# A change to a kernel

A Trainium2 kernel in Tile. Each change is traced through the code before it is run; then its result is given, and at the end why.

## The inputs

From the reference program:

~~~python
kernel_name = 'mk_seq_preln_d2_jaxref_r4_2d83eb'
~~~

The reference program's inputs, by name, type and shape:

~~~text
L0_attn_x: float32 [2, 1024, 512]
L0_attn_Wq: float32 [16, 512, 32]
L0_attn_bq: float32 [16, 32]
L0_attn_Wk: float32 [16, 512, 32]
L0_attn_bk: float32 [16, 32]
L0_attn_Wv: float32 [16, 512, 32]
L0_attn_bv: float32 [16, 32]
L0_attn_Wo: float32 [512, 512]
L0_attn_bo: float32 [512]
L0_ffn_gate_w: float32 [32, 512]
L0_ffn_w_gate_proj: float32 [32, 192, 512]
L0_ffn_w_up_proj: float32 [32, 192, 512]
L0_ffn_w_down_proj: float32 [32, 512, 192]
L1_attn_w_in: float32 [2048, 512]
L1_attn_w_param: float32 [2064, 512]
L1_attn_w_out: float32 [512, 1024]
L1_ffn_lut: float32 [16]
L1_ffn_gate_idx: int32 [1376, 512]
L1_ffn_up_idx: int32 [1376, 512]
L1_ffn_down_idx: int32 [512, 1376]
~~~

## The kernel

This version passes the check below. Parts that the changes do not touch are left out, as marked.

~~~python
from contextlib import ExitStack
from itertools import chain, islice
import concourse.bass as bass
import concourse.tile as tile
from concourse import mybir
from concourse._compat import with_exitstack
F32 = mybir.dt.float32
I32 = mybir.dt.int32
U32 = mybir.dt.uint32
BF16 = mybir.dt.bfloat16
AF = mybir.ActivationFunctionType
ALU = mybir.AluOpType
AX = mybir.AxisListType
PSUM = bass.MemoryType.PSUM
DRAM = bass.MemoryType.DRAM
P = 128
B, T, D = 2, 1024, 512
NT = B * T
NBLK = NT // P
NCC = D // P
LN_EPS = 1e-5
F32_MIN = -3.4028234663852886e38
H, DH = 16, 32
NG = H // 4
TBLK = T // P
E, I, TOPK = 32, 192, 8
NPAIR = E // 2
NHC = 2 * I // P
TT = 512
# ... lines 30 to 36 left out
NCH = 8
ST = 128
NST = T // ST
NSEQ = ST // 64
# ... lines 41 to 44 left out
def _norms(nc, g, x_sb, blocks):
    n = len(blocks)
    mv = g["small"].tile([P, n, 2], F32, tag="ln_mv", name="ln_mv")
    for i, blk in enumerate(blocks):
        stats = g["small"].tile([P, 6], F32, tag="ln_st", name="ln_st")
        nc.vector.bn_stats(stats, x_sb[:, blk, :])
        nc.vector.bn_aggr(mv[:, i, :], stats)
    rstd = g["small"].tile([P, n], F32, tag="ln_rs", name="ln_rs")
    nc.scalar.activation(rstd, mv[:, :, 1], AF.Sqrt, bias=g["eps"])
    nc.vector.reciprocal(rstd, rstd)
    return mv, rstd
def _normed(nc, x_sb, i, blk, norms, pool, row):
    mv, rstd = norms
    xn = pool.tile([P, row[1]], F32, tag=row[0], name="ln_xn")[:, :D]
    nc.vector.tensor_scalar(
        xn, x_sb[:, blk, :], mv[:, i, 0:1], rstd[:, i : i + 1], ALU.subtract, ALU.mult
    )
    return xn
def _turn(nc, g, xn, blk, xnT, psum, tag):
    pt = psum.tile([P, NCC, P], F32, tag=tag, name="ln_pt")
    for cc in range(NCC):
        nc.tensor.transpose(pt[:, cc, :], xn[:, cc * P : (cc + 1) * P], g["ident"])
    nc.scalar.copy(xnT[:, :, blk * P : (blk + 1) * P], pt)
def _layer_norm(nc, g, x_sb, blocks, xnT, pool, psum, tag):
    norms = _norms(nc, g, x_sb, blocks)
    for i, blk in enumerate(blocks):
        xn = _normed(nc, x_sb, i, blk, norms, pool, ("ln_xn", D))
        _turn(nc, g, xn, blk, xnT, psum, tag)
class _Router:
    def __init__(self, tc, g, x_sb, a, pool, rows, acc, left, ready):
        nc = tc.nc
# ... lines 76 to 82 stand in the diff
        self.ones = pool.tile([P, P], F32, tag="ones", name="ones")
        nc.gpsimd.memset(self.ones, 1.0)
        self.before = pool.tile([P, P], F32, tag="before", name="before")
        nc.gpsimd.affine_select(
            self.before, self.ones, pattern=[[1, P]], compare_op=ALU.is_gt, fill=0.0, base=0,
            channel_multiplier=-1,
        )
        self.number = pool.tile([P, NBLK], I32, tag="number", name="number")
        nc.gpsimd.iota(self.number, pattern=[[P, NBLK]], base=0, channel_multiplier=1)
        self.spare = pool.tile([P, NBLK, TOPK], I32, tag="spare", name="spare")
        nc.gpsimd.iota(
            self.spare, pattern=[[P * TOPK, NBLK], [P, TOPK]], base=1 + E * CAP,
            channel_multiplier=1,
        )
        self.first = pool.tile([P, E], I32, tag="first", name="first")
        nc.gpsimd.iota(self.first, pattern=[[CAP, E]], base=1, channel_multiplier=0)
    def count(self, more):
        s = self.pool.tile([P, E], F32, tag="earlier", name="earlier", bufs=3)
        if self.earlier is None:
            self.tc.nc.vector.tensor_copy(s, more)
        else:
            self.tc.nc.vector.tensor_tensor(s, self.earlier, more, ALU.add)
        self.earlier = s
    def route(self, blocks, wk, row_of, bank):
        tc, g, x_sb = self.tc, self.g, self.x_sb
        nc = tc.nc
        n = len(blocks)
        b0 = blocks[0]
# ... lines 111 to 114 left out
        mv, rstd = _norms(nc, g, x_sb, blocks)
        yield
        xr = []
        logits = wk.tile([P, n, E], F32, tag="logits", name="logits")
        for i, blk in enumerate(blocks):
            row = row_of(blk)
            xr.append(row)
            nc.vector.tensor_scalar(
                row[:, :D], x_sb[:, blk, :], mv[:, i, 0:1], rstd[:, i : i + 1],
                ALU.subtract, ALU.mult,
            )
            nc.gpsimd.tensor_copy(row[:, D : D + 1], self.number[:, blk : blk + 1])
        yield
        xT = []
        for row in xr:
            pt = bank("t", [P, NCC, P])
            for cc in range(NCC):
                nc.tensor.transpose(pt[:, cc, :], row[:, cc * P : (cc + 1) * P], g["ident"])
            xT.append(wk.tile([P, NCC, P], F32, tag="rt_xT", name="rt_xT", bufs=n))
            nc.scalar.copy(xT[-1], pt)
            yield
# ... lines 136 to 153 left out
        yield
        pp = bank("p", [P, n, E])
        for i in range(n):
            more = self.earlier is not None
            nc.tensor.matmul(
                pp[:, i, :], lhsT=self.before, rhs=chosen[:, i, :], start=True, stop=not more
            )
            if more:
                nc.tensor.matmul(
                    pp[:, i, :], lhsT=self.ones, rhs=self.earlier, start=False, stop=True
# ... lines 164 to 166 left out
        nc.vector.scalar_tensor_tensor(valid, pp, float(CAP), chosen, ALU.is_lt, ALU.mult)
        key = wk.tile([P, n, E], F32, tag="key", name="key")
        nc.vector.tensor_tensor(
            key, pp, self.first.unsqueeze(1).to_broadcast([P, n, E]), ALU.add
        )
        nc.vector.tensor_tensor(key, key, valid, ALU.mult)
        slot = wk.tile([P, n, TOPK], F32, tag="slot", name="slot")
# ... lines 174 to 177 left out
        nc.vector.scalar_tensor_tensor(
            none, slot, 0.0, self.spare[:, b0 : b0 + n, :], ALU.is_equal, ALU.mult
        )
        nc.vector.tensor_tensor(idx, slot, none, ALU.add)
# ... lines 182 to 186 left out
        nc.vector.tensor_tensor(ex, ex, chosen, ALU.mult)
        den = wk.tile([P, n], F32, tag="den", name="den")
        nc.vector.tensor_reduce(den, ex, AX.X, ALU.add)
        nc.vector.reciprocal(den, den)
        for i in range(n):
            nc.vector.tensor_scalar(
                xr[i][:, D + 1 :], ex[:, i, :], den[:, i : i + 1], None, ALU.mult
            )
        yield
        nc.vector.tensor_tensor(chosen, chosen, valid, ALU.subtract)
        miss = wk.tile([P, n, E], F32, tag="miss", name="miss")
        for i in range(n):
            nc.vector.tensor_tensor(miss[:, i, :], chosen[:, i, :], xr[i][:, D + 1 :], ALU.mult)
        nc.sync.dma_start(
            out=self.left[b0 * P : (b0 + n) * P, :].rearrange("(n p) e -> p n e", p=P), in_=miss
        )
        return blocks, xr, idx
    def send(self, routed, places):
        tc = self.tc
        blocks, xr, idx = routed
        for k in places:
            for i, blk in enumerate(blocks):
                t = tc.nc.gpsimd.indirect_dma_start(
                    out=self.rows[:, :],
                    out_offset=bass.IndirectOffsetOnAxis(ap=idx[:, i, k : k + 1], axis=0),
                    in_=xr[i], in_offset=None,
                )
                tc.declare_no_dep(t.ins, group="sent", reason="distinct slots")
# ... lines 215 to 220 stand in the diff
        nc = self.tc.nc
        total = bank("p", [P, E])
        nc.tensor.matmul(total, lhsT=self.ones, rhs=self.earlier, start=True, stop=True)
        most = self.pool.tile([P, 1], F32, tag="most", name="most")
        nc.vector.tensor_reduce(most, total, AX.X, ALU.max)
        nc.vector.tensor_scalar(self.over, most, float(CAP), None, ALU.is_gt)
def _after(tc, later, earlier, kind=mybir.DependencyClass.Sync):
    tc.add_manual_dep(
        later.ins, earlier.ins.name, mybir.DependencyInfo(kind, mybir.DependencyReason.DATA)
    )
def _attention(tc, g, x_sb, a, router):
    nc = tc.nc
    rows, acc, ready = router.rows, router.acc, router.ready
    with ExitStack() as ctx:
        wp = ctx.enter_context(tc.tile_pool(name="at_w", bufs=1))
        ps_f = ctx.enter_context(tc.tile_pool(name="at_ps_f", bufs=2, space=PSUM))
# ... lines 237 to 241 left out
        rp = inner.enter_context(tc.tile_pool(name="at_row", bufs=4))
        ps_s = inner.enter_context(tc.tile_pool(name="at_ps_s", bufs=4, space=PSUM))
        ps_y = inner.enter_context(tc.tile_pool(name="at_ps_y", bufs=2, space=PSUM))
        def load_x(blocks):
            for blk in blocks:
                nc.sync.dma_start(
                    out=x_sb[:, blk, :], in_=a["x"][blk * P : (blk + 1) * P, :]
                )
        w = {}
        def load_w(n, tag):
            w[n] = wp.tile([P, NCC, D], F32, tag=tag, name=n)
            nc.sync.dma_start(out=w[n], in_=a[n])
        load_x(range(TBLK // 2))
        load_w("wq", "wq")
        load_w("wk", "wk")
        load_x(range(TBLK // 2, TBLK))
        load_w("wv", "wvo")
        load_x(range(TBLK, NBLK))
        cmask = wp.tile([P, P], F32, tag="cmask", name="cmask")
# ... lines 261 to 266 stand in the diff
        blank = rp.tile([P, ROW], F32, tag="row", name="blank")
        nc.gpsimd.memset(blank, 0.0)
        nob = wp.tile([P, 1], I32, tag="nob", name="nob")
        nc.gpsimd.iota(nob, pattern=[[0, 1]], base=NT, channel_multiplier=1)
        nc.gpsimd.tensor_copy(blank[:, D : D + 1], nob)
        def clear():
            for n in range(E * CAPB):
                yield rows[1 + n * P : 1 + (n + 1) * P, :], blank
            for n in range(NBLK + 1):
                yield acc[1][n * P : (n + 1) * P, :], blank[:, :D]
            yield acc[0][NT : NT + P, :], blank[:, :D]
        clearing = clear()
        def clear_some(n, after):
            for dst, src in islice(clearing, n):
                t = nc.sync.dma_start(out=dst, in_=src)
                _after(tc, t, after)
                if src is blank:
                    ready.append(t)
# ... lines 285 to 288 left out
        v = kv.tile([P, TBLK, H // 2, 3, DH], F32, tag="v", name="v")
        nc.gpsimd.memset(v[:, :, :, 1, :], 1.0)
        nc.gpsimd.memset(nm, 0.0)
        for i in range(2):
            for r in (DH, 3 * DH):
                nc.gpsimd.tensor_copy(
                    ka[i][r : r + DH],
                    g["ident"][r : r + DH, r : r + 2].unsqueeze(2).to_broadcast([DH, 2, T]),
                )
        def normalise(b):
            for grp in range(TBLK // 4):
                blocks = range(b * TBLK + grp * 4, b * TBLK + grp * 4 + 4)
                norms = _norms(nc, g, x_sb, blocks)
                yield
                before = None
                for i, blk in enumerate(blocks):
                    xn = _normed(nc, x_sb, i, blk, norms, rp, ("row", ROW))
                    if before:
                        _turn(nc, g, *before, xnT, ps_f, "f")
                    before = xn, blk % TBLK
                    nc.gpsimd.tensor_tensor(
                        x_sb[:, blk, :], x_sb[:, blk, :], bvo[:, 1, :], ALU.add
                    )
                    yield
                _turn(nc, g, *before, xnT, ps_f, "f")
                yield
        def project_v(b):
            for sb in range(TBLK):
                pv = ps_f.tile([P, D], F32, tag="f", name="pv")
# ... lines 318 to 325 left out
                nc.vector.tensor_tensor(
                    v[:, sb, :, 0:3:2, :],
                    pv.rearrange("p (h k d) -> p h k d", k=2, d=DH),
                    bvo[:, 0, :].rearrange("p (h k d) -> p h k d", k=2, d=DH),
                    ALU.add,
                )
                yield
        def project_qk(i):
            b, gi = divmod(i, NG)
            q, k = qa[i % 2], ka[i % 2]
            for r in (DH, 3 * DH):
                nc.gpsimd.memset(q[r : r + DH], 0.0)
            for hf in range(2):
                tok = slice(hf * 512, (hf + 1) * 512)
                for s, (dst, wn) in enumerate(((q, "wq"), (k, "wk"))):
                    pq = ps_f.tile([P, 512], F32, tag="f", name="pq")
                    for cc in range(NCC):
                        nc.tensor.matmul(
                            pq,
                            lhsT=w[wn][:, cc, gi * P : (gi + 1) * P],
                            rhs=xnT[:, cc, hf * 512 : (hf + 1) * 512],
                            start=cc == 0,
                            stop=cc == NCC - 1,
                        )
# ... lines 350 to 377 stand in the diff
                [P, TBLK, 2, 2, 4], F32, tag="mx", name="mx", bufs=2
            )
            nc.gpsimd.memset(mx, F32_MIN)
            piece = {}
            for unit in units:
                sp = [psum.tile([P, 512], F32, tag=tag, name="sp") for _ in range(2)]
                at = []
                c0 = 0
                for tb, pr, k0, k1 in unit:
                    c1 = c0 + (k1 - k0) * P
                    at.append((c0, c1))
                    for hh in range(2):
                        half = slice(hh * 64, hh * 64 + 64)
                        nc.tensor.matmul(
                            sp[hh][:, c0:c1],
                            lhsT=q[half, pr, tb * P : (tb + 1) * P],
                            rhs=k[half, pr, k0 * P : k1 * P],
# ... lines 395 to 398 left out
                for hh in range(2):
                    for (tb, pr, k0, k1), (c0, c1) in zip(unit, at):
                        m = mx[:, tb, pr, hh]
                        if k1 == tb + 1:
                            c1 -= P
                            junk = wk.tile([P, P], F32, tag="junk", name="junk", bufs=1)
                            nc.vector.tensor_tensor_reduce(
                                out=junk, in0=sp[hh][:, c1 : c1 + P], in1=cmask,
                                scale=1.0, scalar=F32_MIN, op0=ALU.add, op1=ALU.max,
                                accum_out=m[:, 3:4],
                            )
                        if c1 > c0:
                            n = piece[tb, pr, hh] = piece.get((tb, pr, hh), -1) + 1
                            nc.vector.tensor_reduce(
                                m[:, n : n + 1], sp[hh][:, c0:c1], AX.X, ALU.max
                            )
                yield
        def fold(i, hf):
            q = qa[i % 2]
            t0 = hf * 4
            nc.vector.tensor_reduce(
                nm.rearrange("p t (h c) -> p t h c", h=2)
# ... lines 421 to 427 stand in the diff
                nc.scalar.copy(
                    q[r : r + DH, :, t0 * P : (t0 + 4) * P],
                    pt[r : r + DH].rearrange("p t c -> p (t c)")
                    .unsqueeze(1).to_broadcast([DH, 2, 512]),
# ... lines 432 to 441 stand in the diff
            inv = dr.tile([4, 512], F32, tag="inv", name="inv")
            raw = wk.tile([P, 2, 512], F32, tag="raw", name="raw", bufs=1)
            for pr in range(2):
                nc.scalar.copy(raw[:, pr, :], y[pr])
                for hh in range(2):
                    j, r = 2 * pr + hh, (DH, 64)[hh]
                    nc.sync.dma_start(out=sums[j : j + 1, :], in_=raw[r : r + 1, pr, :])
            sm = g["small"].tile([P, 16], F32, tag="sm", name="sm", bufs=2)
            nc.sync.dma_start(out=sm, in_=sums.rearrange("j (c f) -> (j c) f", f=16))
            yield
            nc.vector.reciprocal(sm, sm)
            nc.sync.dma_start(out=inv.rearrange("j (c f) -> (j c) f", f=16), in_=sm)
            rb = wk.tile([P, 2, 512], F32, tag="rb", name="rb", bufs=1)
            for j in range(4):
                r = (0, 96)[j % 2]
                nc.sync.dma_start(
                    out=rb[r : r + DH, j // 2, :], in_=inv[j].partition_broadcast(DH)
                )
            yield
            for j in range(4):
                r = (0, 96)[j % 2]
                nc.vector.tensor_tensor(
                    yT[0][j * DH : (j + 1) * DH, gi, qt * 512 : (qt + 1) * 512],
                    raw[r : r + DH, j // 2, :], rb[r : r + DH, j // 2, :], ALU.mult,
                )
        def scores(i, qt, kb):
            q, k = qa[i % 2], ka[i % 2]
            c0 = max(0, kb - 4 * qt) * P
            ps = []
            for j in range(4):
                half = slice((j % 2) * 64, (j % 2) * 64 + 64)
                st = ps_s.tile([P, 512], F32, tag="s", name="st")
                nc.tensor.matmul(
                    st[:, c0:],
                    lhsT=k[half, j // 2, kb * P : (kb + 1) * P],
                    rhs=q[half, j // 2, qt * 512 + c0 : (qt + 1) * 512],
                    start=True,
                    stop=True,
                )
                n = turn[0] % 12
                turn[0] += 1
                if n < TBLK:
                    pT = router.pool.tile([P, ROW], F32, tag=f"row{n}", name="pT")[:, :512]
                else:
                    pT = pp.tile([P, 512], F32, tag=f"p{n}", name="pT")
# ... lines 487 to 499 stand in the diff
                half = slice((j % 2) * 64, (j % 2) * 64 + 64)
                nc.tensor.matmul(
                    y[j // 2][half, c0:],
                    lhsT=v[:, kb, h // 2, h % 2 : h % 2 + 2, :].rearrange("p k d -> p (k d)"),
                    rhs=ps[j][:, c0:],
                    start=kb == 0,
# ... lines 506 to 513 stand in the diff
                for cc in range(NCC):
                    nc.tensor.matmul(
                        po, lhsT=y[:, cc, tb * P : (tb + 1) * P], rhs=w["wo"][:, cc, :],
                        start=cc == 0, stop=cc == NCC - 1,
                    )
                blk = b * TBLK + tb
                nc.vector.tensor_tensor(x_sb[:, blk, :], x_sb[:, blk, :], po, ALU.add)
                yield
        def run(steps):
# ... lines 523 to 535 stand in the diff
            def sending():
                for _ in range(TBLK // 2):
# ... lines 538 to 543 stand in the diff
            psum = ctx.enter_context(tc.tile_pool(name="rt_ps", bufs=2, space=PSUM))
            def bank(tag, shape):
                return psum.tile(shape, F32, tag=tag, name="rt_" + tag)
            def row_of(blk):
                return router.pool.tile(
                    [P, ROW], F32, tag=f"row{blk % TBLK}", name="row"
                )
            out = project_out(1, y)
            routed, routing = [], iter(())
            for grp in range(2):
                for _ in range(4):
                    next(out)
                    routed += advance(routing)
                    routed += advance(routing)
                while len(routed) < grp:
                    routed += advance(routing)
                if grp:
                    run(router.send(routed[0], range(4)))
                blocks = range(TBLK + grp * 4, TBLK + grp * 4 + 4)
                routing = router.route(blocks, sk, row_of, bank)
            run(out)
            while len(routed) < 2:
                routed += advance(routing)
            run(router.send(routed[1], range(4)))
            for r in routed:
                run(router.send(r, range(4, TOPK)))
            router.finish(bank)
        def advance(routing):
            try:
                next(routing)
            except StopIteration as end:
                return [end.value] if end.value else []
            return []
        def first_groups():
            norm, first = normalise(0), project_qk(0)
            for _ in range(6):
                next(norm)
            for _ in range(2):
                next(first)
                for _ in range(2):
                    next(norm)
            run(norm)
            run(first)
            other = chain(project_v(0), project_qk(1))
# ... lines 588 to 596 stand in the diff
            if gi == 0:
                yT[0] = wp.tile([P, NG, T], F32, tag="yT", name="yT")
            follows = i + 1 < ngr
            more = maxima(i + 1, ps_f, "f") if follows else iter(())
            y = None
            blocks = [(qt, kb) for qt in range(2) for kb in range(4 * qt + 4)]
            made = []
            def one(n):
                nonlocal y
                qt, kb = blocks[n]
                if kb == 0:
# ... lines 608 to 622 stand in the diff
                    run(project_v(b))
# ... lines 624 to 670 stand in the diff
def _look_up(tc, g, a, pool, lut, ffn_w):
    nc = tc.nc
    half = FI // 2
    pieces = []
    for src, dst in (("gidx", "wg"), ("uidx", "wu")):
        for cc in range(NCC):
            for hf in range(2):
                cols = slice(hf * half, (hf + 1) * half)
                pieces.append((P, half, a[src][:, cc, cols], ffn_w[dst][:, cc, cols]))
    for fc in range(NFC - 1):
        pieces.append((P, D, a["didx"][:, fc, :], ffn_w["wd"][:, fc, :]))
    pieces.append((FTAIL, D, a["didx_tail"], ffn_w["wd_tail"]))
    for n, width, src, dst in pieces:
# ... lines 684 to 688 left out
        for k in range(NLUT):
            if k == 0:
                nc.vector.tensor_scalar(
                    acc, short, float(k), lut[:n, k : k + 1], ALU.is_equal, ALU.mult
                )
            else:
                hit = pool.tile([P, half], BF16, tag="hit", name="hit", bufs=2)[:n, :width]
                nc.vector.tensor_scalar(hit, short, float(k), None, ALU.is_equal)
                nc.vector.scalar_tensor_tensor(
                    acc, hit, lut[:n, k : k + 1], acc, ALU.mult, ALU.add
# ... lines 699 to 701 left out
            yield
# ... lines 703 to 726 left out
def _sparse_experts(tc, g, a, router, ffn_w, load, loaded, fetch):
    nc = tc.nc
    rows, acc = router.rows, router.acc
    HB = P // 2
    HALF = CAP // 2
    with ExitStack() as ctx:
        def pool(name, bufs, space=None):
            kw = {} if space is None else {"space": space}
            return ctx.enter_context(
                tc.tile_pool(name=name, bufs=bufs, reuse_waits="tile", **kw)
# ... lines 737 to 745 left out
        def load_rows(e):
# ... lines 747 to 751 left out
            needed = [s for sent in router.sent for s in chain(*sent[: E - e])]
            for s in needed:
                _after(tc, got, s)
            tc.declare_no_dep(
                got.ins, group="sent", keep=[s.ins for s in needed],
# ... lines 757 to 759 left out
        def transpose(xg, t):
            xgT, tok, rw = t
            nc.vector.tensor_copy(tok, xg[:, :, D])
            yield
            for j in range(CAPB):
                pt = ps_t.tile([P, NCC, P], F32, tag="t", name="xg_ps")
                for cc in range(NCC):
                    nc.tensor.transpose(pt[:, cc, :], xg[:, j, cc * P : (cc + 1) * P], g["ident"])
                nc.scalar.copy(xgT[:, :, j * P : (j + 1) * P], pt)
                yield
        def gates(e, xgT, wgu, hT, hU):
            for m, h in ((0, 0), (1, 0), (0, 1), (1, 1), (2, 0), (2, 1)):
# ... lines 772 to 781 left out
                elif m == 1:
                    nc.vector.tensor_tensor(hT[:, cols], s, pg, ALU.mult)
                else:
                    s = wk.tile([P, HALF], F32, tag="s", name="s", bufs=3)
                    nc.scalar.activation(s[HB:], pg[:HB], AF.Silu)
                    for r, c0, c1 in ((0, 0, SPLIT), (HB, SPLIT, CAP)):
                        c0, c1 = max(c0, h * HALF), min(c1, (h + 1) * HALF)
                        if c0 < c1:
                            o = c0 - (SPLIT if r else 0)
                            i = slice(c0 - h * HALF, c1 - h * HALF)
                            nc.vector.tensor_tensor(
                                hU[r : r + HB, o : o + c1 - c0], s[HB:, i], pg[HB:, i], ALU.mult
# ... lines 794 to 796 left out
                yield
        turn = [0]
        def down(hT, hU, wd, tok, rw):
            for pair in ((0, 3), (1, 4), (2,)):
                po = [ps_o.tile([P, D], F32, tag="o", name="po") for _ in pair]
# ... lines 802 to 813 left out
                for o, j in zip(po, pair):
                    y = wk.tile([P, D], F32, tag="y", name="y", bufs=6)
                    nc.scalar.activation(y, o, AF.Copy, scale=rw[:, j : j + 1])
                    nc.gpsimd.indirect_dma_start(
                        out=acc[turn[0] % 2][:, :],
                        out_offset=bass.IndirectOffsetOnAxis(ap=tok[:, j : j + 1], axis=0),
                        in_=y, in_offset=None, compute_op=ALU.add,
                    )
                    turn[0] += 1
                yield
# ... lines 824 to 832 left out
        for _ in transpose(came[0], t):
            pass
        before = iter(())
        for n, e in enumerate(order):
# ... lines 837 to 840 left out
            turning = iter(())
            if n + 1 < E:
                t = turned(order[n + 1], came[n + 1])
                turning = transpose(came[n + 1], t)
            for i, _ in enumerate(gates(e, xgT, wgu, hT, hU)):
                next(turning, None)
                if i % 2 == 0:
                    next(before, None)
                for _ in range(2):
                    next(look_up, None)
            for _ in before:
                pass
            before = down(hT, hU, wd, tok, rw)
            if n + 2 < E:
                loaded.append(load(order[n + 2]))
                came.append(load_rows(order[n + 2]))
            next(look_up, None)
            next(fetch, None)
        for _ in before:
            pass
        for _ in chain(look_up, fetch):
            pass
def _left_over(tc, g, x_sb, a, left, acc):
    nc = tc.nc
    with ExitStack() as ctx:
        wp = ctx.enter_context(tc.tile_pool(name="ex_w", bufs=2))
# ... lines 867 to 869 left out
        ps_o = ctx.enter_context(tc.tile_pool(name="ex_ps_o", bufs=2, space=PSUM))
        dr = ctx.enter_context(tc.tile_pool(name="ex_dr", bufs=1, space=DRAM))
        one = ctx.enter_context(tc.tile_pool(name="ex_one", bufs=1))
        xnT = one.tile([P, NCC, NT], F32, tag="xnT", name="xnT")
# ... lines 874 to 876 left out
        for grp in range(NBLK // 4):
# ... lines 878 to 882 left out
            pt = ps_o.tile([P, P], F32, tag="o", name="wt_ps")
            nc.tensor.transpose(pt, lw.rearrange("p b e -> p (b e)"), g["ident"])
            wt = wk.tile([P, P], F32, tag="wt", name="wt")
            nc.vector.tensor_copy(wt, pt)
# ... lines 887 to 889 left out
        def down(tt, hT, wd):
            for j in range(TT // P):
# ... lines 892 to 897 left out
                blk = tt * (TT // P) + j
                nc.vector.tensor_tensor(x_sb[:, blk, :], x_sb[:, blk, :], po, ALU.add)
        pending = None
        for pair in range(NPAIR):
            w = {}
            for n, m in (("wg", 2 * I), ("wu", 2 * I), ("wd", D)):
                w[n] = wp.tile([P, NCC if n != "wd" else NHC, m], F32, tag=n, name=n)
                nc.sync.dma_start(out=w[n], in_=a[n][pair])
            for tt in range(NTT):
# ... lines 907 to 914 left out
                for c in range(NHC):
# ... lines 916 to 928 left out
                    nc.gpsimd.tensor_tensor(s, s, rw[:, c, :], ALU.mult)
                    nc.vector.tensor_tensor(hT[:, c, :], s, pu, ALU.mult)
                if pending is not None:
# ... lines 932 to 935 left out
def _state_space(tc, g, a, w, acc, x3, then):
    nc = tc.nc
    HB = P // 2
    NROW = B * SCH
    with ExitStack() as ctx:
        def pool(name, bufs, space=None):
            kw = {} if space is None else {"space": space}
            return ctx.enter_context(
                tc.tile_pool(name=name, bufs=bufs, reuse_waits="tile", **kw)
            )
        one = pool("ss_one", 1)
# ... lines 947 to 949 left out
        ps_f = pool("ss_ps_f", 2, PSUM)
# ... lines 951 to 953 left out
        tri = one.tile([P, P], F32, tag="tri", name="tri")
        nc.scalar.dma_start(out=tri, in_=a["consts"][:, 1, :])
        wdt = one.tile([P, NCC, SH], F32, tag="wdt", name="wdt")
        nc.scalar.dma_start(out=wdt, in_=a["wdt"])
        mask = one.tile([P, P], F32, tag="mask", name="mask")
        nc.vector.tensor_scalar(mask, tri, 1.0, 1e30, ALU.subtract, ALU.mult)
# ... lines 960 to 962 left out
        def prepare(st):
# ... lines 964 to 970 left out
            for b in range(B):
                nc.vector.tensor_tensor(x[:, b, :], x[:, b, :], part[:, b, :], ALU.add)
# ... lines 973 to 976 left out
            nc.scalar.activation(rstd, mv[:, :, 1], AF.Sqrt, bias=g["eps"])
            nc.vector.reciprocal(rstd, rstd)
            yield
            t = xT[st] = xp.tile([P, NCC, B, ST], F32, tag="xT", name="xT")
            for b in range(B):
                xn = wk.tile([P, D], F32, tag="xn", name="xn")
                nc.vector.tensor_scalar(
                    xn, x[:, b, :], mv[:, b, 0:1], rstd[:, b : b + 1],
                    ALU.subtract, ALU.mult,
                )
                pt = ps_t.tile([P, NCC, P], F32, tag="t", name="xn_ps")
                for cc in range(NCC):
                    nc.tensor.transpose(pt[:, cc, :], xn[:, cc * P : (cc + 1) * P], g["ident"])
                nc.scalar.copy(t[:, :, b, :], pt)
            yield
# ... lines 992 to 1007 left out
            nc.vector.tensor_scalar(neg, d, -1.0, None, ALU.mult)
            nc.vector.tensor_tensor(d, d, neg, ALU.min)
            nc.scalar.activation(d, d, AF.Exp)
            nc.scalar.activation(d, d, AF.Ln, bias=1.0)
# ... lines 1012 to 1018 left out
            yield
            pt = ps_t.tile([P, NROW], F32, tag="t", name="la_ps")
            nc.tensor.transpose(pt, la, g["ident"][:NROW, :NROW])
            laT = wk.tile([P, NROW], F32, tag="laT", name="laT", bufs=1)
            nc.vector.tensor_copy(laT, pt)
# ... lines 1024 to 1031 left out
            yield
        def features(st):
            f = ft[st] = {}
            def group(wn, c0):
                pf = ps_f.tile([P, B, ST], F32, tag="f", name="pf")
# ... lines 1037 to 1042 left out
            for n, wn in (("b", "wb"), ("c", "wc"), ("x", "win")):
                f[n] = big.tile([P, SCH, SH, CT], F32, tag="ft_" + n, name="ft_" + n)
                for hp in range(NHP):
# ... lines 1046 to 1056 left out
                    yield
                f[n] = f[n].rearrange("p c h t -> p c (h t)")
            gate[st] = big.tile([P, B, NHP, ST], F32, tag="gate", name="gate")
            for hp in range(NHP):
# ... lines 1061 to 1065 left out
                yield
        def rows_of(c):
            return [(s, b, b * SCH + s * NCH + c) for s in range(NSEQ) for b in range(B)]
        def begin(k):
# ... lines 1070 to 1076 left out
            pt = ps_t.tile([P, 2, NSEQ, P], F32, tag="t", name="bx_ps")
            for s in range(NSEQ):
                nc.tensor.transpose(pt[:, 0, s, :], f["b"][:, s * NCH + c, :], g["ident"])
                nc.tensor.transpose(pt[:, 1, s, :], f["x"][:, s * NCH + c, :], g["ident"])
            bx = wk.tile([P, 2, NSEQ, B, SD], F32, tag="bx", name="bx")
            nc.scalar.copy(bx.rearrange("p k s b d -> p k s (b d)"), pt)
            dec = wk.tile([P, NSEQ, B, P], F32, tag="dec", name="dec")
            for s, b, r in rows_of(c):
                nc.vector.scalar_tensor_tensor(
                    dec[:, s, b], csb[:, s, b], csT[st][:, r : r + 1], mask,
# ... lines 1087 to 1090 left out
            if c < NCH - 1:
                xd = wk.tile([P, NSEQ, B, SD], F32, tag="xd", name="xd")
                for s in range(NSEQ):
                    nc.gpsimd.tensor_tensor(
                        xd[:, s], bx[:, 1, s],
                        dec[:, s, :, P - 1 : P].to_broadcast([P, B, SD]), ALU.mult,
                    )
            if c > 0:
# ... lines 1099 to 1103 left out
                nc.gpsimd.tensor_tensor(cd, f["c"][:, c :: NCH, :], ec, ALU.mult)
            return bx, dec, xd, cd, ec
        def weights(k, dec):
# ... lines 1107 to 1120 left out
            for b in range(B):
                nc.vector.tensor_tensor(wgt[:, :, b, :], ps_cb[b], dec[:, :, b, :], ALU.mult)
            return wgt
        state = [None]
        def products(k, bx, xd, cd, ec, wgt):
# ... lines 1126 to 1138 left out
            for s in range(NSEQ):
                for b in range(B):
# ... lines 1141 to 1145 left out
                    if s:
                        _after(tc, m, first[b], mybir.DependencyClass.NoSync)
# ... lines 1148 to 1156 left out
            if not last:
# ... lines 1158 to 1160 left out
                else:
                    for s in range(NSEQ):
                        nc.vector.scalar_tensor_tensor(
                            new[:, s, :], state[0][:, s, :], ec[:, s, P - 1 : P],
                            ps_st[:, s, :], ALU.mult, ALU.add,
                        )
                state[0] = new
            for b in range(B):
# ... lines 1169 to 1171 left out
                for h2 in range(2):
# ... lines 1173 to 1175 left out
                    nc.vector.tensor_tensor(gt, y[:, :, :, h2, :], gt, ALU.mult)
        def project_out(st):
            for b in range(B):
# ... lines 1179 to 1185 left out
                nc.vector.tensor_tensor(x, x, po, ALU.add)
                r = block(st, b) * P
                nc.sync.dma_start(out=x3[r : r + P, :], in_=x)
                yield
        def step(it, n=1):
            for _ in range(n):
                next(it, None)
        for st in range(2):
            for _ in prepare(st):
                pass
        for _ in features(0):
# ... lines 1197 to 1199 left out
        for st in range(NST):
# ... lines 1201 to 1203 left out
            feats = features(st + 1) if st + 1 < NST else iter(())
            out = project_out(st - 1) if st else iter(())
            ahead = prepare(st + 2) if st + 2 < NST else iter(())
            for c in range(NCH):
                k = st * NCH + c
                more = k + 1 < NST * NCH
# ... lines 1210 to 1214 left out
                if c >= 4:
                    step(ahead)
                step(feats)
                if c == NCH - 1 and more:
# ... lines 1219 to 1221 left out
                if more:
# ... lines 1223 to 1225 left out
        for _ in project_out(NST - 1):
            pass
    return result
def _feed_forward(tc, g, wg, wu, wd, x3, out):
    nc = tc.nc
    with ExitStack() as ctx:
        def pool(name, bufs, space=None):
            kw = {} if space is None else {"space": space}
            return ctx.enter_context(
                tc.tile_pool(name=name, bufs=bufs, reuse_waits="tile", **kw)
# ... lines 1236 to 1243 left out
        def tokens(tt):
            return [b * TBLK + 2 * tt + i for i in range(2) for b in range(B)]
        def normalise(tt):
            x = wk.tile([P, TT // P, D], F32, tag="x", name="x")
            xT = wk.tile([P, NCC, TT], F32, tag="xT", name="xT")
            for j, blk in enumerate(tokens(tt)):
                nc.sync.dma_start(out=x[:, j, :], in_=x3[blk * P : (blk + 1) * P, :])
            _layer_norm(nc, g, x, range(TT // P), xT, wk, ps_t, "t")
            return x, xT
        def down(tt, hT, x):
            for j, blk in enumerate(tokens(tt)):
# ... lines 1255 to 1261 left out
                nc.vector.tensor_tensor(x[:, j, :], x[:, j, :], po, ALU.add)
                nc.sync.dma_start(out=out[blk * P : (blk + 1) * P, :], in_=x[:, j, :])
        ready = normalise(0)
        pending = None
        for tt in range(NTT):
            x, xT = ready
            hT = wk.tile([P, NFC, TT], F32, tag="hT", name="hT")
            for fc in range(NFC):
# ... lines 1270 to 1283 left out
                nc.vector.tensor_tensor(hT[:n, fc, :], s[:n, :], pu[:n, :], ALU.mult)
            if pending is not None:
                down(*pending)
            pending = (tt, hT, x)
            if tt + 1 < NTT:
                ready = normalise(tt + 1)
        down(*pending)
@with_exitstack
def kernel_body(ctx: ExitStack, tc: tile.TileContext, a: dict, out: bass.AP):
# ... lines 1293 to 1315 left out
    with tc.tile_pool(name="tokens", bufs=1, side="right") as tok:
        x_sb = tok.tile([P, NBLK, D], F32, tag="x", name="x_sb")
        router = _Router(tc, g, x_sb, a, pool, rows, acc, left, [])
        _attention(tc, g, x_sb, a, router)
# ... lines 1320 to 1322 left out
        some = nc.values_load(router.over[0:1, 0:1], min_val=0, max_val=1)
# ... lines 1324 to 1326 left out
    wo = second.enter_context(
        tc.tile_pool(name="ss_wo", bufs=1, side="right", reuse_waits="tile")
    )
    third = ExitStack()
    wf = third.enter_context(
        tc.tile_pool(name="ss_wf", bufs=1, side="right", reuse_waits="tile")
# ... lines 1333 to 1336 left out
    def fetch():
        for n in ("wb", "wc", "win"):
            for c in range(0, w[n].shape[2], 512):
                nc.sync.dma_start(out=w[n][:, :, c : c + 512], in_=a[n][:, :, c : c + 512])
                yield
        nc.sync.dma_start(out=w["wout"], in_=a["wout"])
        yield
    _sparse_experts(tc, g, a, router, ffn_w, load, loaded, fetch())
    first.close()
    def last_weights():
        third.close()
        lw = second.enter_context(
            tc.tile_pool(name="ff_w", bufs=1, side="right", reuse_waits="tile")
# ... lines 1350 to 1365 left out
    time = tok * SH + head
# ... lines 1367 to 1372 left out
def layout(inputs):
# ... lines 1374 to 1378 left out
    def heads(w):
        return rows(w.transpose(1, 0, 2).reshape(D, H * DH))
# ... lines 1381 to 1384 left out
    out = {
# ... lines 1386 to 1390 left out
        "bqk": np.stack(
            [i["L0_attn_bq"].reshape(NG, P).T, i["L0_attn_bk"].reshape(NG, P).T], axis=1
# ... lines 1393 to 1430 left out
~~~

## The check

Each version is built for the chip and then run in the instruction-level simulator with its race detector on. The run must end, and the outputs must be finite and agree with the reference within bounds. A version can fail by a data race, a semaphore race, a deadlock, NaN or inf, wrong values, a read of memory that it has not written, or a refusal by the build. The simulator fills memory that was never written with NaN and refuses most reads of bytes that still belong to an earlier tile. Tile gives a tile its slot at its first write; tiles of one tag take their slots in the order in which the code first writes them, while other ready work may be reordered; a deadlock over slots is found when the kernel is built. The race detector takes semaphore waits and drains, with what follows from them, as order. Queue order serves between TensorE's matmuls and transposes, except in the row-tile case below; on another engine it does not order a compute instruction's write after an earlier compute instruction's read, whatever the distance. It also counts as data races, when nothing orders them, two engines on one PSUM bank and 32-partition quadrant, reads included; two matmuls from different row tiles of one tiling mode into one bank and quadrant; and two Pool instructions in which different Q7 cores both read or both write the same 16 partitions, the cores being counted from each operand's start partition. A wait on an engine's compute instruction covers its earlier compute instructions. Most reads of SBUF or PSUM bytes last written under another tensor's name are refused, padding included.

## Change 1, to the kernel above

~~~diff
--- before.py
+++ after.py
@@ -76,7 +76,7 @@
         self.tc, self.g, self.x_sb = tc, g, x_sb
         self.pool, self.rows, self.acc, self.left, self.ready = pool, rows, acc, left, ready
         self.sent = [[[] for _ in range(TOPK)] for _ in range(B)]
-        self.earlier = None
+        self.earlier = self.mask = None
         self.over = pool.tile([P, 1], I32, tag="over", name="over")
         self.wr = pool.tile([P, NCC, E], F32, tag="wr", name="wr")
         nc.scalar.dma_start(out=self.wr, in_=a["wr"])
@@ -215,6 +215,7 @@
                 tc.add_to_no_dep_group("sent", t.ins)
                 for r in self.ready:
                     _after(tc, t, r)
+                _after(tc, t, self.mask, mybir.DependencyClass.NoSync)
                 self.sent[blk // TBLK][k].append(t)
                 yield
     def finish(self, bank):
@@ -261,6 +262,8 @@
         nc.scalar.dma_start(out=cmask, in_=a["consts"][:, 3, :])
         bqk = wp.tile([P, 2, NG], F32, tag="bqk", name="bqk")
         nc.scalar.dma_start(out=bqk, in_=a["bqk"])
+        bqs = wp.tile([P, NG], F32, tag="bqs", name="bqs")
+        nc.vector.tensor_scalar(bqs, bqk[:, 0, :], DH**-0.5, None, ALU.mult)
         bvo = wp.tile([P, 2, D], F32, tag="bvo", name="bvo")
         for i in range(2):
             nc.scalar.dma_start(out=bvo[:, i, :], in_=a["bvo"][i].partition_broadcast(P))
@@ -350,28 +353,34 @@
                     for j in range(4):
                         r, to = j * DH, (j % 2) * 2 * DH
                         o = dst[to : to + DH, j // 2, tok]
-                        bias = bqk[r : r + DH, s, gi : gi + 1]
-                        if s == 0:
-                            nc.vector.tensor_scalar(
-                                o, pq[r : r + DH], bias, DH**-0.5, ALU.add, ALU.mult
+                        scale = (DH**-0.5, 1.0)[s]
+                        if j % 2:
+                            bias = (bqs, bqk[:, 1])[s][r : r + DH, gi : gi + 1]
+                            nc.scalar.activation(
+                                o, pq[r : r + DH], AF.Identity, bias=bias, scale=scale
                             )
                         else:
-                            nc.scalar.activation(o, pq[r : r + DH], AF.Identity, bias=bias)
+                            bias = bqk[r : r + DH, s, gi : gi + 1]
+                            nc.vector.tensor_scalar(
+                                o, pq[r : r + DH], bias, scale, ALU.add, ALU.mult
+                            )
                     yield
         mxs = {}
         units = [[]]
         room = 4
-        for tb in range(TBLK):
-            for pr in range(2):
-                k0 = 0
-                while k0 <= tb:
-                    if not room:
-                        units.append([])
-                        room = 4
-                    k1 = min(tb + 1, k0 + room)
-                    units[-1].append((tb, pr, k0, k1))
-                    room -= k1 - k0
-                    k0 = k1
+        for tb, pr in (
+            (7, 0), (0, 0), (6, 0), (1, 0), (5, 0), (2, 0), (4, 0), (3, 0),
+            (3, 1), (0, 1), (6, 1), (1, 1), (5, 1), (2, 1), (4, 1), (7, 1),
+        ):
+            k0 = 0
+            while k0 <= tb:
+                if not room:
+                    units.append([])
+                    room = 4
+                k1 = min(tb + 1, k0 + room)
+                units[-1].append((tb, pr, k0, k1))
+                room -= k1 - k0
+                k0 = k1
         def maxima(i, psum, tag):
             q, k = qa[i % 2], ka[i % 2]
             mx = mxs[i] = g["small"].tile(
@@ -421,7 +430,7 @@
                 [:, :, :, DH : DH + 2].rearrange("p t h c -> p t c h"),
                 mxs[i][:, t0 : t0 + 4], AX.X, ALU.max, negate=True,
             )
-            pt = ps_f.tile([P, 4, P], F32, tag="f", name="nm_ps")
+            pt = ps_s.tile([P, 4, P], F32, tag="s", name="nm_ps")
             for t in range(4):
                 nc.tensor.transpose(pt[:, t, :], nm[:, t, :], g["ident"])
             for r in (DH, 3 * DH):
@@ -432,10 +441,7 @@
                 )
         yT = [None]
         turn = [0]
-        later = []
-        def tick():
-            if later and next(later[0], later) is later:
-                later.pop(0)
+        division = iter(())
         def finish(i, qt, y):
             gi = i % NG
             sums = dr.tile([4, 512], F32, tag="sums", name="sums")
@@ -487,13 +493,16 @@
                 e = nc.scalar.activation(pT[:, c0:], st[:, c0:], AF.Exp)
                 if kb >= 4 * qt:
                     d = pT[:, c0 : c0 + P]
-                    nc.gpsimd.affine_select(
-                        d, d, pattern=[[1, P]], compare_op=ALU.is_ge, fill=0.0,
-                        base=0, channel_multiplier=-1,
+                    router.mask = tc.keep_in_program_order(
+                        nc.gpsimd.affine_select(
+                            d, d, pattern=[[1, P]], compare_op=ALU.is_ge, fill=0.0,
+                            base=0, channel_multiplier=-1,
+                        )
                     )
                 ps.append(pT)
             return ps, e
         def values(i, qt, kb, ps, y):
+            nonlocal division
             c0 = max(0, kb - 4 * qt) * P
             for j in range(4):
                 h = 4 * (i % NG) + j
@@ -506,8 +515,8 @@
                     stop=kb == 4 * qt + 3,
                 )
             if kb == 4 * qt + 3:
-                later.append(finish(i, qt, y))
-                next(later[-1])
+                division = finish(i, qt, y)
+                next(division)
         def project_out(b, y):
             for tb in range(TBLK):
                 po = ps_f.tile([P, D], F32, tag="f", name="po")
@@ -523,13 +532,15 @@
             for _ in steps:
                 pass
         def route_first():
-            ready = []
+            ready, sent = [], []
             def bank(tag, shape):
                 return ps_f.tile(shape, F32, tag="f", name="rt_" + tag)
             def row_of(blk):
                 return rp.tile([P, ROW], F32, tag="row", name="row")
             def routing():
                 for blk in range(0, TBLK, 2):
+                    while blk > 2 * len(sent) + 2:
+                        yield
                     routed = yield from router.route([blk, blk + 1], wk, row_of, bank)
                     ready.append(router.send(routed, range(TOPK)))
                     yield
@@ -538,6 +549,7 @@
                     while not ready:
                         yield
                     yield from ready.pop(0)
+                    sent.append(True)
             return routing(), sending()
         def route_last(y):
             sk = ctx.enter_context(tc.tile_pool(name="rt_wk", bufs=1))
@@ -588,9 +600,9 @@
             for u, _ in enumerate(maxima(0, ps_s, "s")):
                 if u % 3:
                     next(other)
-                if u == 8:
-                    fold(0, 0)
+            fold(0, 0)
             run(other)
+            fold(0, 1)
             load_w("wo", "wvo")
         def group(i, beside, sending):
             b, gi = divmod(i, NG)
@@ -608,15 +620,16 @@
                     y = [ps_y.tile([P, 512], F32, tag="y", name="y") for _ in range(2)]
                 values(i, qt, kb, made[n], y)
             for n in range(0, len(blocks), 2):
+                if n:
+                    next(more, None)
+                ps, e = scores(i, *blocks[n])
+                made.append(ps)
                 next(more, None)
-                for m in (n, n + 1):
-                    ps, e = scores(i, *blocks[m])
-                    made.append(ps)
-                    if m == n:
-                        next(more, None)
+                made.append(scores(i, *blocks[n + 1])[0])
                 clear_some(8, e)
-                turning = n and blocks[n][1] == 0
-                if not turning:
+                if n not in (0, 2):
+                    next(more, None)
+                elif n == 0:
                     next(more, None)
                 next(beside, None)
                 if n == 0 and gi == 0 and b:
@@ -624,47 +637,49 @@
                     load_w("wo", "wvo")
                 if n:
                     one(n - 1)
-                if turning:
+                if n in (4, 6):
                     next(more, None)
-                else:
-                    tick()
                 one(n)
                 next(beside, None)
+                if n in (2, 6, 10) and not (n == 2 and i == 0):
+                    next(division, None)
                 for _ in range(3):
                     next(sending, None)
-                if n == 4 and follows:
-                    fold(i + 1, 0)
+            ahead = project_qk(i + 2) if i + 2 < ngr else iter(())
             if i + 2 == NG:
                 run(beside)
-            ahead = project_qk(i + 2) if i + 2 < ngr else iter(())
             next(ahead, None)
-            one(len(blocks) - 1)
-            run(ahead)
             run(more)
             if follows:
+                fold(i + 1, 0)
+            one(len(blocks) - 1)
+            for _ in range(2):
+                next(ahead, None)
+            if follows:
                 fold(i + 1, 1)
+            run(ahead)
+            next(division, None)
         ngr = B * NG
-        with tc.manual_schedule(engines={mybir.EngineType.PE, mybir.EngineType.DVE}):
+        ordered = {getattr(mybir.EngineType, n) for n in ("PE", "DVE", "Activation")}
+        with tc.manual_schedule(engines=ordered):
             first_groups()
-            fold(0, 1)
             beside, sending = iter(()), iter(())
             for i in range(ngr):
                 if i == 2:
                     beside = normalise(1)
                 group(i, beside, sending)
                 if i == NG - 1:
-                    tick()
                     out = project_out(0, yT[0])
                     for _ in range(4):
                         next(out)
-                    tick()
+                    run(division)
                     run(out)
                     load_w("wv", "wvo")
                     beside, sending = route_first()
-            while later:
-                tick()
+            for _ in sending:
+                next(beside, None)
             run(beside)
-            run(sending)
+            run(division)
         y = yT[0]
         inner.close()
         route_last(y)
~~~

### Trace

1. The hunks, in order.
 - `_Router.__init__` adds `self.mask = None`.
 - `send` adds a NoSync edge from `self.mask` to each indirect DMA.
 - `bqs` is a new [P, 4] tile in `wp`, written by VectorE.
 - `project_qk` splits each `pq` bank between ScalarE (odd j) and VectorE (even j).
 - `units` visits (tb, pr) in a new order.
 - `fold` takes its bank from `ps_s` tag "s" instead of `ps_f` tag "f".
 - The `later`/`tick` list becomes the single `division`.
 - `scores` records the mask through `tc.keep_in_program_order`.
 - `route_first` throttles itself with `sent`.
 - `first_groups` and `group` move `fold`, `more`, `ahead` and `division`.
 - ScalarE joins the manual engines, and the tail drains differently.

2. Mask edge. Could `self.mask` still be None in a `send`? Sends start at i = 4, after `scores` has set it at kb = 0 ≥ 4*qt in group 0. Each edge runs from a mask already emitted to a later DMA on the same Pool queue, so no edge points backward. What `keep_in_program_order` returns is not printed; `_after` needs its `.ins`. The printed lines show nothing against it.

3. `bqs`. It is written from `bqk` after the DMA of `bqk`, under its own name, and a tile dependency covers both. ScalarE computes scale*in + bias, so q gets pq*s + b*s, which equals VectorE's (pq + b)*s. For k, `bqk[:, 1]` with scale 1.0 agrees too. Odd j reads `pq[32:64]` or `pq[96:128]` with the bias on the same partitions, and writes partition 64. Even j reads 0 or 64 and writes 0. PSUM reads and SBUF writes are legal for both engines.

4. Can the two engines collide in the `pq` bank? VectorE reads quadrants 0 and 2, ScalarE 1 and 3. By the Trainium skill's PSUM page, different quadrants of one bank run clean together, so no collision arises even if Tile leaves them parallel. The writes go to rows 0-31 and 64-95 of `dst`, which are disjoint. The memset and `fold` keep rows 32-63 and 96-127.

5. Units by hand. (7,0) gives 0-4 and 4-8. (0,0) leaves room 3, (6,0) gives 0-3 and 3-7. (1,0) leaves 2, (5,0) gives 0-2 and 2-6. (2,0) leaves 1, (4,0) gives 0-1 and 1-5. (3,0) fills one unit. That is 36 blocks in 9 units. The pr = 1 list does the same: 4, 1+3, 4, 2+2, 4, 3+1, 4, 4, 4. In all 18 units, none mixing pr. Do the columns of `m` overflow? Each (tb, pr, hh) has at most two off-diagonal pieces, columns 0 and 1, and the diagonal uses column 3. Unused columns hold F32_MIN from the memset. No overflow.

6. `next(other)` in `first_groups` runs for u in 0..17 with u % 3 nonzero, 12 times. `project_v(0)` yields 8 and `project_qk(1)` yields 4, so no StopIteration. `fold(0, 0)` then comes after every unit of `maxima(0)`, and `fold(0, 1)` after `run(other)`, which writes only v, `qa[1]` and `ka[1]`.

7. In `group`, the calls to `more` are: n=0: 2; n=2: 2; n=4: 4; n=6: 4; n=8: 3; n=10: 3; total 18, and `run(more)` finishes it. Is a unit of `maxima(i+1)` ever computed after `fold(i+1, ·)` has put the negated maxima in q? Both folds come after `run(more)`, so all units see zeroed rows. This matters more with the new order, where (7,0) comes first and (7,1) last.

8. `ahead` is `project_qk(i+2)`, which overwrites `qa[i%2]` and `ka[i%2]`. Its first `next` comes after the loop, when `scores` of blocks 10 and 11 are emitted. The remaining `one(11)` reads only `made`, v and y. `maxima(i+1)` and `fold(i+1, ·)` use the other parity. At i = 2, `run(beside)` still precedes the first `next(ahead)`, so `xnT` of batch 1 is complete for `project_qk(4)`.

9. `ps_s` slots. Can `fold`'s fifth user of a four-buffer tag deadlock? Every st tile has its only reader, the Exp, emitted right after its matmul; `fold`'s pt has its copies emitted before `fold` returns. So no tile waits on an accessor emitted later. The tile is [P, 4, P] F32, one 2 KiB bank; 2 + 4 + 2 banks in `ps_f`, `ps_s` and `ps_y` stay unchanged.

10. `division` is overwritten in `values`; could a half-run division be lost, or hold `raw` (bufs=1)? qt 0 ends at block 3, handled by `one(n - 1)` at n = 4: part 1. n = 6 gives part 2, n = 10 part 3. qt 1 ends at `one(11)` after the loop: part 1. The closing `next(division, None)` gives part 2. The next group at n = 2 gives part 3, before the new finish at n = 4. At i = 0, n = 2 is skipped with an empty iterator. So each `raw` and `rb` has its last VectorE read emitted before the next first write. With ScalarE ordered, the copy into `raw` therefore waits only on earlier work.

11. Boundary i = 3. The first four `project_out(0, ...)` tokens blocks need qt 0, done at n = 10. Then `run(division)` writes qt 1, then `run(out)` reads it. `yT` for batch 1 is first written later, at i = 4, n = 10. After i = 7, `run(division)` comes before `route_last`.

12. pT rotation: 12 slots. At iteration n, blocks n-1, n, n+1 are live, 3 × 4 = 12; block n-2 was consumed by `one` in the previous iteration. Calling `scores(n + 1)` after a unit of `more` changes nothing here. `ps_f` users still consume their banks inside one visible step; lines 136-153 and 164-166 of `route` are not shown.

13. Throttle. Pair blk = 4 starts only when `len(sent)` ≥ 1, so at most two pairs, four "row" tiles, are live with bufs=4. By then `blank` has no readers left: at 48 clears a group, its DMAs are all emitted before i = 4 if CAPB is 5 (5·32 + 18 = 178). Can the tail loop spin forever? `for _ in sending: next(beside, None)` advances routing whenever `ready` is empty; when routing is blocked, an unsent pair lets `sending` proceed. `run(beside)` then meets `len(sent)` = 4, so the guard is open.

14. ScalarE in program order: its instructions depend on earlier emitted work only. `rstd`, `rt_xT`, `raw` and pT are first written there, and the printed lifetimes end before the next write of each single-buffer slot. No cycle appears.

15. Weighing: no fault was met. The riskiest new access is the ScalarE copy into the single `raw` slot while an earlier division might be unfinished; `if n in (2, 6, 10) and not (n == 2 and i == 0)` with the group's closing `next(division, None)` closes it. The unseen behaviour of `keep_in_program_order` is the remaining uncertainty. The forecast is a pass.

Verdict before the run: it passes the check (chance of passing: 82 in 100).

### Result

The version passed the check.

## Why change 1 passed

A near version deadlocked:

~~~text
DeadlockException: Deadlock detected!
Tile row_4651 (needed by I-4653, InstTensorCopy from kernel.py::126) is waiting for a slot of tag 'row' (without tag= or offset=, a tile's tag is its name) of pool 'at_row' (bufs=4); all of that tag's slots are held by row_3776, row_3779, row_4184, row_4187.
If the tiles on a line above must be live at the same time, raise bufs= for their tag or give some of them another tag.
  line 1438, in kernel: with _tile.TileContext(nc) as tc:
~~~

From that version to this one:

~~~diff
--- before.py
+++ after.py
@@ -533,5 +533,5 @@
                 pass
         def route_first():
-            ready = []
+            ready, sent = [], []
             def bank(tag, shape):
                 return ps_f.tile(shape, F32, tag="f", name="rt_" + tag)
@@ -540,4 +540,6 @@
             def routing():
                 for blk in range(0, TBLK, 2):
+                    while blk > 2 * len(sent) + 2:
+                        yield
                     routed = yield from router.route([blk, blk + 1], wk, row_of, bank)
                     ready.append(router.send(routed, range(TOPK)))
@@ -548,4 +550,5 @@
                         yield
                     yield from ready.pop(0)
+                    sent.append(True)
             return routing(), sending()
         def route_last(y):
@@ -674,6 +677,7 @@
                     load_w("wv", "wvo")
                     beside, sending = route_first()
+            for _ in sending:
+                next(beside, None)
             run(beside)
-            run(sending)
             run(division)
         y = yT[0]
~~~

The place most easily broken is the four-slot tag "row" of `at_row`. `row_of` takes two of its tiles per routed pair, and each stays live until its last indirect DMA in `send` reads it. `while blk > 2 * len(sent) + 2` keeps this right: blk = 4 waits for one `sent.append(True)`, so at most two pairs hold tiles.

The near version lacks that guard. A pair needs 2 × 8 = 16 sends, three per iteration of `group`, while routing advances two steps per iteration, so a later pair can start too early. Its message fits: `row_4651` waits while `row_3776`, `row_3779`, `row_4184` and `row_4187` hold all four slots, by their numbers likely two pairs.

The message does not print the rest of the cycle. The waiting write that it names is the Pool copy into `row[:, D : D + 1]`. Likely, the waiting pair's row writes, on VectorE or Pool, sit in a kept order ahead of later masks or of work that those need, and the unsent DMAs of an earlier pair that holds slots follow those masks through the new NoSync edge.

The tail changed too. With the guard, the old `run(beside)` before `run(sending)` would spin if routing were still blocked there (not run); `for _ in sending: next(beside, None)` would then advance both.

The deciding rule, from the message: a tile waits until a slot of its tag is free.

On a chip. No chip run of this version is shown, and a pass in the simulator leaves that open.

The trace in hindsight. Step 13 decided it: it ran the guard at blk = 4, bounded the live rows at two pairs in four slots, and checked that the tail loop ends. The recounts agree: 18 units, 18 calls of `more` in the loop, 12 calls of `next(other)` against 8 + 4 yields, and 178 clears with CAPB 5. Step 15 ranked the `raw` slot as riskiest, while the near version broke at the "row" slots. Step 2 left open what `keep_in_program_order` returns; the pass settles that `_after` accepts it. Step 12 rested on left-out lines of `route`, and step 13 took CAPB as 5 on a condition.

To carry over. When a producer generator takes tiles from a tag and a separate generator emits their last reads, compare how fast each is advanced and check that a guard bounds the unread tiles by `bufs`. Check too that the final drain still advances both once one can wait for the other.
